# A change to a kernel

A Trainium2 kernel in Tile for eight cores. Each change is traced through the code before it is run; then its result is given, and at the end why.

## The inputs

From the reference program:

~~~python
kernel_name = 'mk_flamingo_gated_d1_seqx_r2_3557a7'
~~~

The reference program's inputs, by name, type and shape, before any split over the cores:

~~~text
x: bfloat16 [16, 512, 512]
ctx_1024: bfloat16 [16, 512, 512]
g_xattn: bfloat16 [1]
g_ffn: bfloat16 [1]
L0_xattn_Wq: bfloat16 [512, 1024]
L0_xattn_Wk: bfloat16 [512, 1024]
L0_xattn_Wv: bfloat16 [512, 1024]
L0_xattn_Wo: bfloat16 [1024, 512]
L0_ffn_W_r: bfloat16 [512, 512]
L0_ffn_W_k: bfloat16 [512, 512]
L0_ffn_W_v: bfloat16 [512, 512]
L0_ffn_mu_r: bfloat16 [512]
L0_ffn_mu_k: bfloat16 [512]
~~~

## The kernel

This version passes the check below.

~~~python
from concourse import mybir
import concourse.bass as bass
from concourse.libnrt import PhysicalAddress, get_dma_mask_from_physical, logical_to_physical_core_id
F32 = mybir.dt.float32
BF = mybir.dt.bfloat16
I32 = mybir.dt.int32
AF = mybir.ActivationFunctionType
ALU = mybir.AluOpType
B = 2
S = 512
D = 512
H = 16
NP = 8
VW = 66
EPS = 1e-5
CLAMP = 60.0
def input_shard_spec():
    ax = ("core_a", "core_b", "hbm")
    return {"x": (ax, None, None), "ctx_1024": (ax, None, None)}
def kernel(tc, ins, outs):
    nc = tc.nc
    out = outs[0]
    x_d, c_d = ins["x"], ins["ctx_1024"]
    groups = [list(range(8))]
    with (
        tc.sbuf_pool(name="const", bufs=1) as cst,
        tc.sbuf_pool(name="work", bufs=2) as wk,
        tc.sbuf_pool(name="recv", bufs=1) as rp,
        tc.psum_pool(name="ps_s", bufs=2) as ps_s,
        tc.psum_pool(name="ps_m", bufs=2) as ps_m,
        tc.psum_pool(name="ps_o", bufs=1) as ps_o,
        tc.psum_pool(name="ps_t", bufs=1) as ps_t,
    ):
        x_sb = [cst.tile([128, 4, D], BF, name=f"x{b}") for b in range(B)]
        c_sb = [wk.tile([128, 4, D], BF, name="raw", bufs=3) for b in range(B)]
        wq = cst.tile([128, 4, 1024], BF, name="wq")
        wk_ = cst.tile([128, 4, 1024], BF, name="wk_")
        wv = cst.tile([128, 4, 1024], BF, name="wv")
        wo = cst.tile([128, 8, D], BF, name="wo")
        wfrT = cst.tile([128, 4, 4, 128], BF, name="wfrT")
        wfkT = cst.tile([128, 4, 4, 128], BF, name="wfkT")
        wfvT = cst.tile([128, 4, 4, 128], BF, name="wfvT")
        def load_act(dst, src, b, lo=0, hi=4):
            nc.sync.dma_start(out=dst[:, lo:hi, :],
                              in_=src[b].rearrange("(t p) d -> p t d", p=128)[:, lo:hi, :])
        def load_w(dst, name, lo=None, hi=None):
            src = ins[name].rearrange("(c p) n -> p c n", p=128)
            if lo is None:
                nc.sync.dma_start(out=dst[:], in_=src)
            else:
                nc.sync.dma_start(out=dst[:, :, lo:hi], in_=src[:, :, lo:hi])
        load_act(c_sb[0], c_d, 0, 0, 2)
        load_act(c_sb[0], c_d, 0, 2, 4)
        load_w(wk_, "L0_xattn_Wk", 0, 256)
        load_act(x_sb[0], x_d, 0)
        load_w(wk_, "L0_xattn_Wk", 256, 512)
        load_w(wq, "L0_xattn_Wq", 0, 512)
        load_w(wv, "L0_xattn_Wv", 0, 512)
        load_w(wk_, "L0_xattn_Wk", 512, 1024)
        load_w(wq, "L0_xattn_Wq", 512, 1024)
        load_w(wv, "L0_xattn_Wv", 512, 1024)
        mu = cst.tile([128, 2, 4], BF, name="mu")
        g_raw = cst.tile([128, 2], BF, name="g_raw")
        wfk = wk.tile([128, 4, D], BF, name="raw", bufs=3)
        load_w(wfk, "L0_ffn_W_k")
        load_act(c_sb[1], c_d, 1)
        load_act(x_sb[1], x_d, 1)
        load_w(wo, "L0_xattn_Wo")
        nc.sync.dma_start(out=mu[:, 0, :], in_=ins["L0_ffn_mu_r"].rearrange("(c p) -> p c", p=128))
        nc.sync.dma_start(out=mu[:, 1, :], in_=ins["L0_ffn_mu_k"].rearrange("(c p) -> p c", p=128))
        nc.sync.dma_start(out=g_raw[:, 0:1], in_=ins["g_xattn"][:].partition_broadcast(128))
        nc.sync.dma_start(out=g_raw[:, 1:2], in_=ins["g_ffn"][:].partition_broadcast(128))
        wfr = wk.tile([128, 4, D], BF, name="raw", bufs=3)
        load_w(wfr, "L0_ffn_W_r")
        wfv = wk.tile([128, 4, D], BF, name="raw", bufs=3)
        load_w(wfv, "L0_ffn_W_v")
        ident = cst.tile([128, 128], BF, name="ident")
        nc.gpsimd.memset(ident[:], 1.0)
        nc.gpsimd.affine_select(ident[:], ident[:], [[-1, 128]], ALU.is_equal, 0.0,
                                base=0, channel_multiplier=1)
        vaug = [cst.tile([128, 4, H, VW], BF, name=f"vaug{b}") for b in range(B)]
        nc.gpsimd.memset(vaug[0][:, :, :, 64:66], 1.0)
        band = cst.tile([128, 2, 384], BF, name="band")
        nc.gpsimd.memset(band[:], 8.0 * CLAMP)
        for lo, sgn in ((0, -1), (256, 1)):
            blk = band[:, :, lo:lo + 128]
            nc.gpsimd.affine_select(blk, blk, [[0, 2], [sgn, 128]], ALU.is_ge, -16384.0,
                                    base=0, channel_multiplier=-sgn)
        nc.gpsimd.memset(vaug[1][:, :, :, 64:66], 1.0)
        every = [rp.tile([128, 7, D], BF, name=f"every{i}") for i in range(4)]
        for e in every:
            nc.gpsimd.memset(e[:].rearrange("p r d -> p (r d)").bitcast(F32), 0.0)
        mub = cst.tile([128, 2, 4, 128], BF, name="mub")
        gt = cst.tile([128, 2], F32, name="gt")
        rcs = cst.tile([128, 32, 4], F32, name="rcs")
        def small_consts():
            nc.gpsimd.tensor_copy(mub[:], mu[:].unsqueeze(3).to_broadcast([128, 2, 4, 128]))
            nc.scalar.activation(gt[:], g_raw[:], AF.Tanh)
            nc.vector.tensor_scalar(gt[:, 1:2], gt[:, 1:2], 0.5, None, ALU.mult)
        def rstd_ops(var, n, res):
            h = wk.tile([128, n], F32, name=f"nv{n}", bufs=3)
            y = wk.tile([128, n], F32, name=f"ny{n}", bufs=4)
            q = wk.tile([128, n], F32, name=f"nq{n}", bufs=3)
            res.append(y)
            yield nc.vector.tensor_scalar(h[:], var, 0.5, 0.5 * EPS, ALU.mult, ALU.add)
            yield nc.vector.tensor_scalar(y[:].bitcast(I32), h[:].bitcast(I32), -0.5, float(0x5F3759DF - 0x400000),
                                          ALU.mult, ALU.add)
            for _ in range(2):
                if n == 1:
                    yield nc.vector.scalar_tensor_tensor(q[:], y[:], y[:], h[:], ALU.mult, ALU.mult)
                else:
                    yield nc.vector.tensor_tensor(q[:], y[:], y[:], ALU.mult)
                    yield nc.vector.tensor_tensor(q[:], q[:], h[:], ALU.mult)
                yield nc.vector.scalar_tensor_tensor(y[:], q[:], 1.5, y[:], ALU.subtract, ALU.mult)
        def transpose_block(dst, src, on_act=False):
            pt = ps_t.tile([128, 512], BF, name="pt")
            for c in range(4):
                nc.tensor.transpose(pt[:, c * 128:(c + 1) * 128], src[:, c * 128:(c + 1) * 128], ident[:])
            res = pt[:, 0:512].rearrange("p (c t) -> p c t", c=4)
            if on_act:
                nc.scalar.activation(dst, res, AF.Copy)
            else:
                nc.vector.tensor_copy(dst, res)
        def stats(mv, src):
            st = wk.tile([128, 6], F32, name="st")
            nc.vector.bn_stats(st[:], src)
            nc.vector.bn_aggr(mv, st[:])
        cT = [None] * B
        xnT = [None] * B
        def flip_many(dst, srcs, pt, act, scale=None):
            for k, src in enumerate(srcs):
                for c in range(4):
                    o = k * 512 + c * 128
                    nc.tensor.transpose(pt[:, o:o + 128], src[:, c * 128:(c + 1) * 128], ident[:])
            n = len(srcs)
            res = pt.rearrange("p (t c q) -> p t c q", t=n, c=4)
            if act:
                nc.scalar.activation(dst[:, 0:act], res[:, 0:act], AF.Copy, scale=1.0 if scale is None else scale)
            if act < n:
                nc.vector.tensor_copy(dst[:, act:n], res[:, act:n])
        def flip_pair(dst, srcs, act, scale=None):
            pt = ps_m.tile([128, 512], F32, name="pm")[:].bitcast(BF)
            flip_many(dst, srcs, pt, act, scale)
        def prep_c(b, t):
            if cT[b] is None:
                cT[b] = wk.tile([128, 4, 4, 128], BF, name="cT")
            flip_pair(cT[b][:, t:t + 2], [c_sb[b][:, t + k, :] for k in range(2)], 2)
        mv4 = {}
        def prep_x_ops(b, t, g=2):
            mv = wk.tile([128, g, 2], F32, name=f"mv{g}", bufs=2)
            sts = []
            for k in range(g):
                st = wk.tile([128, 6], F32, name="st", bufs=4)
                yield nc.vector.bn_stats(st[:], x_sb[b][:, t + k, :])
                sts.append(st)
            for k in range(g):
                yield nc.vector.bn_aggr(mv[:, k, :], sts[k][:])
            res = []
            for k in range(0, g, 2):
                mvs[b, t + k] = (mv[:, k:k + 2, :], res, k)
            yield from rstd_ops(mv[:, :, 1], g, res)
        mvs = {}
        def norm_x_ops(b, t):
            mv, (rs,), o = mvs[b, t]
            xn = wk.tile([128, 2, D], BF, name="xn2")
            mvs[b, t] = xn
            for k in range(2):
                yield nc.vector.tensor_scalar(xn[:, k, :], x_sb[b][:, t + k, :], mv[:, k, 0:1], rs[:, o + k:o + k + 1],
                                              ALU.subtract, ALU.mult)
        def prep_x(b, t, act=1):
            if xnT[b] is None:
                xnT[b] = wk.tile([128, 4, 4, 128], BF, name="xnT")
            xn = mvs.pop((b, t))
            flip_pair(xnT[b][:, t:t + 2], [xn[:, k, :] for k in range(2)], act)
        def transpose_weight(raw, dst, t, scale=None):
            flip_pair(dst[:, t:t + 2], [raw[:, t + k, :] for k in range(2)], 2, scale)
        def proj_v(b, t, n):
            pm = ps_m.tile([128, 512], F32, name="pm")
            for c in range(4):
                nc.tensor.matmul(pm[:], lhsT=cT[b][:, t, c, :],
                                 rhs=wv[:, c, n * 512:(n + 1) * 512], start=c == 0, stop=c == 3)
            nc.scalar.activation(vaug[b][:, t, n * 8:(n + 1) * 8, 0:64],
                                 pm[:].rearrange("p (h d) -> p h d", h=8), AF.Copy)
        kT, qT = {}, {}
        def proj(dst, nm, w, src, b, p):
            pm = ps_m.tile([128, 512], F32, name="pm")
            for c in range(4):
                nc.tensor.matmul(pm[:].rearrange("p (t q) -> p t q", t=4), lhsT=w[:, c, p * 128:(p + 1) * 128],
                                 rhs=src[b][:, :, c, :],
                                 start=c == 0, stop=c == 3)
            t = wk.tile([128, S], BF, name=nm, bufs=12)
            nc.scalar.activation(t[:], pm[:], AF.Copy)
            dst[b, p] = t
        def proj_k(b, p):
            proj(kT, "kT", wk_, cT, b, p)
        def proj_q(b, p):
            proj(qT, "qT", wq, xnT, b, p)
        def kblocks(i):
            return [j for j in (i - 1, i, i + 1) if 0 <= j < 4]
        def scores(b, i, p):
            js = kblocks(i)
            w = 128 * len(js)
            k, q = kT[b, p], qT[b, p]
            sp = ps_s.tile([128, 2, 512], F32, name="sp")
            for n, j in enumerate(js):
                for h in range(2):
                    nc.tensor.matmul(sp[:, h, n * 128:(n + 1) * 128],
                                     lhsT=k[64 * h:64 * h + 64, j * 128:(j + 1) * 128],
                                     rhs=q[64 * h:64 * h + 64, i * 128:(i + 1) * 128], start=True, stop=True)
            return sp
        def clamp(b, i, p, sp):
            w = 128 * len(kblocks(i))
            sc = wk.tile([128, 2, 384], F32, name="sc", bufs=3)
            off = 128 if i == 0 else 0
            nc.vector.scalar_tensor_tensor(sc[:, :, 0:w], sp[:, :, 0:w], -8.0 * CLAMP,
                                           band[:, :, off:off + w], ALU.max, ALU.min)
            return sc
        def expo(b, i, p, sc):
            w = 128 * len(kblocks(i))
            PT = wk.tile([128, 2, 384], BF, name="PT", bufs=4)
            nc.scalar.activation(PT[:, :, 0:w], sc[:, :, 0:w], AF.Exp, scale=0.125)
            return PT
        ons, pos, ots = {}, {}, {}
        def attend(b, i, p, PT):
            js = kblocks(i)
            r = b * 4 + i
            if p == 0:
                ons[r] = wk.tile([128, 1024], BF, name="on", bufs=2)
            if p % 2 == 0:
                pos[r] = ps_o.tile([128, 4, 65], F32, name="po")
            po = pos[r]
            for h in range(2):
                for n, j in enumerate(js):
                    nc.tensor.matmul(po[:, 2 * (p % 2) + h, :], lhsT=PT[:, h, n * 128:(n + 1) * 128],
                                     rhs=vaug[b][:, j, 2 * p + h, 0:65],
                                     start=n == 0, stop=n == len(js) - 1)
        def recip(b, i, p):
            r = b * 4 + i
            nc.vector.reciprocal(rcs[:, r * 4 + p // 2, :].unsqueeze(2), pos[r][:, :, 64:65])
        def scale(b, i, p):
            r = b * 4 + i
            g = p // 2
            rc = rcs[:, r * 4 + g, :].unsqueeze(2)
            nc.vector.tensor_tensor(ons[r][:, g * 256:(g + 1) * 256].rearrange("p (h d) -> p h d", h=4),
                                    pos[r][:, :, 0:64], rc.to_broadcast([128, 4, 64]), ALU.mult)
        def flip_on(r, half):
            if half == 0:
                ots[r] = wk.tile([128, 8, 128], BF, name="ot", bufs=2)
            transpose_block(ots[r][:, 4 * half:4 * half + 4, :], ons[r][:, 512 * half:512 * half + 512], on_act=True)
        x1s = {}
        x2T = {}
        mixed, kss, sgs = {}, {}, {}
        def out_proj(b, t, part=(0, 8)):
            r = b * 4 + t
            if part[0] == 0:
                pms[r] = ps_m.tile([128, 512], F32, name="pm")
            for p in range(*part):
                nc.tensor.matmul(pms[r][:], lhsT=ots[r][:, p, :], rhs=wo[:, p, :],
                                 start=p == 0, stop=p == NP - 1)
        pms, xns = {}, {}
        def norm2_ops(b, t):
            r = b * 4 + t
            x1 = wk.tile([128, D], F32, name="x1", bufs=3)
            x1s[r] = x1
            yield nc.vector.scalar_tensor_tensor(x1[:], pms.pop(r)[:], gt[:, 0:1], x_sb[b][:, t, :], ALU.mult, ALU.add)
            st = wk.tile([128, 6], F32, name="st", bufs=4)
            yield nc.vector.bn_stats(st[:], x1[:])
            mv = wk.tile([128, 2], F32, name="mv1", bufs=4)
            yield nc.vector.bn_aggr(mv[:], st[:])
            res = []
            yield from rstd_ops(mv[:, 1:2], 1, res)
            xn = wk.tile([128, D], BF, name="xn", bufs=2)
            xns[r] = xn
            yield nc.vector.tensor_scalar(xn[:], x1[:], mv[:, 0:1], res[0][:], ALU.subtract, ALU.mult)
        def turn(b, t):
            r = b * 4 + t
            x2 = wk.tile([128, 4, 130], BF, name="x2T", bufs=2)
            if t == 0:
                nc.gpsimd.memset(x2[:, :, 0:2], 0.0)
            else:
                nc.vector.tensor_copy(x2[:, :, 0:2], x2T[r - 1][:, :, 128:130])
            transpose_block(x2[:, :, 2:130], xns.pop(r)[:], on_act=True)
            x2T[r] = x2
        def mix_ops(b, t):
            r = b * 4 + t
            cur = x2T[r][:, :, 2:130]
            prv = x2T[r][:, :, 1:129]
            df = wk.tile([128, 4, 128], BF, name="df", bufs=2)
            yield nc.vector.tensor_tensor(df[:], cur, prv, ALU.subtract)
            xr = wk.tile([128, 4, 128], BF, name="xr", bufs=2)
            xk = wk.tile([128, 4, 128], BF, name="xk", bufs=2)
            if r >= 6:
                yield nc.vector.tensor_tensor(xk[:], df[:], mub[:, 1], ALU.mult)
                yield nc.vector.tensor_tensor(xk[:], xk[:], prv, ALU.add)
            else:
                nc.gpsimd.tensor_tensor(xk[:], df[:], mub[:, 1], ALU.mult)
                nc.gpsimd.tensor_tensor(xk[:], xk[:], prv, ALU.add)
            nc.gpsimd.tensor_tensor(xr[:], df[:], mub[:, 0], ALU.mult)
            nc.gpsimd.tensor_tensor(xr[:], xr[:], prv, ALU.add)
            mixed[r] = (xr, xk)
        def ffn_k(b, t):
            xr, xk = mixed[b * 4 + t]
            pk = ps_m.tile([128, 512], F32, name="pm")
            for n in range(4):
                for c in range(4):
                    nc.tensor.matmul(pk[:, n * 128:(n + 1) * 128], lhsT=wfkT[:, n, c, :],
                                     rhs=xk[:, c, :], start=c == 0, stop=c == 3)
            ks = wk.tile([128, 512], BF, name="ks")
            ka = wk.tile([128, 512], F32, name="ka", bufs=1)
            if b * 4 + t == 7:
                nc.scalar.activation(ka[:, 0:256], pk[:, 0:256], AF.Relu)
                nc.vector.tensor_scalar(ka[:, 256:512], pk[:, 256:512], 0.0, None, ALU.max)
                nc.scalar.activation(ks[:, 0:256], ka[:, 0:256], AF.Square)
                nc.vector.tensor_tensor(ks[:, 256:512], ka[:, 256:512], ka[:, 256:512], ALU.mult)
            else:
                nc.scalar.activation(ka[:], pk[:], AF.Relu)
                nc.scalar.activation(ks[:], ka[:], AF.Square)
            kss[b * 4 + t] = ks
        def ffn_r(b, t):
            xr, xk = mixed[b * 4 + t]
            pr = ps_m.tile([128, 512], F32, name="pm")
            for c in range(4):
                nc.tensor.matmul(pr[:].rearrange("p (t q) -> p t q", t=4), lhsT=xr[:, c, :], rhs=wfrT[:, :, c, :],
                                 start=c == 0, stop=c == 3)
            sg = wk.tile([128, D], F32, name="sg")
            nc.scalar.activation(sg[:], pr[:], AF.Tanh, scale=0.5)
            sgs[b * 4 + t] = sg
        def ffn_v(b, t):
            ks = kss.pop(b * 4 + t)
            pv = ps_m.tile([128, 512], F32, name="pm")
            for c in range(4):
                nc.tensor.matmul(pv[:].rearrange("p (t q) -> p t q", t=4), lhsT=ks[:, c * 128:(c + 1) * 128],
                                 rhs=wfvT[:, :, c, :], start=c == 0, stop=c == 3)
            pms[b * 4 + t] = pv
        def finish_ops(b, t):
            sg, pv = sgs.pop(b * 4 + t), pms.pop(b * 4 + t)
            yield nc.vector.scalar_tensor_tensor(sg[:], sg[:], 1.0, pv[:], ALU.add, ALU.mult)
            y = wk.tile([128, D], BF, name="y")
            ys[b * 4 + t] = y
            (nc.vector if b * 4 + t == 7 else nc.gpsimd).tensor_tensor(y[:], sg[:], x1s[b * 4 + t][:], ALU.add)
        ys = {}
        outv = out.rearrange("(r b) s d -> b s r d", r=8)
        def gather(cc, b, t, y):
            rows = slice(t * 128, (t + 1) * 128)
            nc.sync.dma_start(out=outv[b, rows, 0, :], in_=y[:])
            for arm in tc.SwitchCoreId([mybir.EngineType.Pool], n=256):
                first = arm.logical - arm.logical % 8
                phys = [logical_to_physical_core_id(first + r, arm.node_id_4, trn_type="TRN2") for r in range(8)]
                masks = [get_dma_mask_from_physical(p, phys[0]) for p in phys]
                r = arm.logical % 8
                if r:
                    to = PhysicalAddress.from_phys(phys[0])
                    cc.remote_dma(every[t][:, r - 1, :], y[:], remote_sem=cc.sems[t], pid=to.pnc,
                                  routing_id=to.rid, dma_engine_mask=masks[r])
                else:
                    if t == 0:
                        cc.wait_entry_barrier(synchronizes=[e[:] for e in every])
                    inc = sum(bin(m).count("1") for m in masks[1:])
                    cc.wait_inc(cc.sems[t], inc, acquire=[every[t][:]])
            nc.sync.dma_start(out=outv[b, rows, 1:8, :], in_=every[t][:])
        def gathers():
            for b in range(B):
                yield
                with tc.collective(replica_groups=groups, shared_outs=[e[:] for e in every], sems=4,
                                   stream=f"post{b}") as cc:
                    for t in range(4):
                        if t:
                            yield
                        gather(cc, b, t, ys.pop(b * 4 + t))
            yield
        gath = gathers()
        next(gath)
        NU = 64
        units = [(r // 4, r % 4, p) for r in range(8) for p in range(NP)]
        Z, M, ends = {}, {}, set()
        def put(where, n, *fs):
            where.setdefault(n, []).extend(fs)
        def micro(n, gen, plan):
            for k, count in enumerate(plan):
                put(M, n + k, *[lambda: next(gen, None)] * count)
        def warm(k):
            pt = ps_t.tile([128, 512], BF, name="pt")
            for _ in range(k):
                nc.tensor.transpose(pt[:, 0:128], ident[:], ident[:])
        L = lambda f, *a: (lambda: f(*a))
        K, Q, V = (lambda b, p: L(proj_k, b, p)), (lambda b, p: L(proj_q, b, p)), (lambda b, t, h: L(proj_v, b, t, h))
        W = lambda raw, dst, t: L(transpose_weight, raw, dst, t, gt[:, 1:2] if raw is wfv else None)
        plan = {
            0: (Q(0, 2), Q(0, 3), K(0, 4), Q(0, 4)),
            1: (K(0, 5), Q(0, 5), V(0, 0, 1)),
            2: (K(0, 6), Q(0, 6), K(0, 7), Q(0, 7)),
            3: (V(0, 1, 1), V(0, 2, 0), L(prep_c, 1, 0), L(prep_c, 1, 2)),
            4: (V(0, 2, 1), L(prep_x, 1, 0), L(prep_x, 1, 2), W(wfk, wfkT, 0), small_consts),
            5: (W(wfk, wfkT, 2), K(1, 0), Q(1, 0)),
            6: (V(0, 3, 0), W(wfr, wfrT, 0)),
            7: (V(0, 3, 1), W(wfr, wfrT, 2), K(1, 1)),
            8: (W(wfv, wfvT, 0), W(wfv, wfvT, 2), Q(1, 1), K(1, 2), Q(1, 2)),
            9: (K(1, 3), Q(1, 3)),
            12: (K(1, 4), Q(1, 4)),
            13: (K(1, 5), Q(1, 5), V(1, 0, 0)),
            14: (V(1, 1, 0),),
            15: (K(1, 6),),
            16: (Q(1, 6), K(1, 7)),
            17: (Q(1, 7), V(1, 0, 1)),
            18: (V(1, 1, 1),),
            19: (V(1, 2, 0),),
            20: (V(1, 2, 1),),
            23: (V(1, 3, 0),),
            24: (V(1, 3, 1),),
        }
        for d, work in plan.items():
            put(Z, d, *work)
        micro(1, prep_x_ops(1, 0), (12,))
        micro(2, norm_x_ops(1, 0), (2,))
        micro(2, prep_x_ops(1, 2), (12,))
        micro(3, norm_x_ops(1, 2), (2,))
        for r in range(8):
            b, t = r // 4, r % 4
            n = 4 * r
            Z.setdefault(n + 3, []).insert(1, L(flip_on, r, 0))
            if r < 7:
                put(Z, n + 5, L(flip_on, r, 1))
                put(Z, n + 6, L(out_proj, b, t))
                micro(n + 7, norm2_ops(b, t), (5, 5))
                if r < 6:
                    Z.setdefault(n + 9, []).insert(0, L(turn, b, t))
                    micro(n + 10, mix_ops(b, t), (4,))
                    Z.setdefault(n + 11, []).extend([L(ffn_k, b, t), L(ffn_r, b, t)])
                    put(Z, n + 12, L(ffn_v, b, t))
                    micro(n + 13, finish_ops(b, t), (2,))
                    ends.add(n + 13)
                else:
                    put(Z, 32, L(turn, b, t))
                    micro(33, mix_ops(b, t), (4,))
                    put(Z, 33, L(ffn_k, b, t), L(ffn_r, b, t), L(ffn_v, b, t))
                    micro(34, finish_ops(b, t), (2,))
                    ends.add(34)
            else:
                put(Z, 32, L(out_proj, b, t, (0, 4)), L(flip_on, r, 1), L(out_proj, b, t, (4, 8)))
                micro(33, norm2_ops(b, t), (11,))
                put(Z, 33, L(turn, b, t), L(warm, 20))
                micro(34, mix_ops(b, t), (4,))
                put(Z, 34, L(ffn_k, b, t), L(ffn_r, b, t), L(ffn_v, b, t))
                micro(35, finish_ops(b, t), (2,))
                ends.add(35)
        E = mybir.EngineType
        with tc.manual_schedule(engines={E.PE, E.Activation, E.DVE, E.Pool}):
            warm(24)
            cT[0] = wk.tile([128, 4, 4, 128], BF, name="cT")
            for t in (0, 2):
                pt = ps_s.tile([128, 2, 512], F32, name="sp")[:, 0, :].bitcast(BF)
                flip_many(cT[0][:, t:t + 2], [c_sb[0][:, t + k, :] for k in range(2)], pt, 2 - t)
            for _ in prep_x_ops(0, 0, 4):
                pass
            for t in (0, 2):
                for _ in norm_x_ops(0, t):
                    pass
            for p in range(4):
                proj_k(0, p)
            proj_v(0, 0, 0)
            proj_v(0, 1, 0)
            prep_x(0, 0, 2)
            prep_x(0, 2, 0)
            proj_q(0, 0)
            proj_q(0, 1)
            PTs = {}
            for d in range(max(ends) + 1):
                now = units[2 * d:2 * d + 2]
                prev = units[2 * d - 2:2 * d] if d else []
                sps = [scores(*u) for u in now]
                todo = list(Z.get(d, ()))
                small = list(M.get(d, ()))
                def one():
                    if small:
                        small.pop(0)()
                scs = []
                for u, sp in zip(now, sps):
                    scs.append(clamp(*u, sp))
                    one()
                if now:
                    PTs[now[0]] = expo(*now[0], scs[0])
                while small and not now:
                    one()
                if todo:
                    todo.pop(0)()
                for u in prev:
                    attend(*u, PTs.pop(u))
                if prev:
                    recip(*prev[1])
                    one()
                    scale(*prev[1])
                while small:
                    one()
                if now:
                    PTs[now[1]] = expo(*now[1], scs[1])
                for f in todo:
                    f()
                if d in ends:
                    next(gath)
~~~

## The check

Each version is built for the chip and then run in the instruction-level simulator with its race detector on. The run must end, and the outputs must be finite and agree with the reference within bounds. A version can fail by a data race, a semaphore race, a deadlock, NaN or inf, wrong values, a read of memory that it has not written, or a refusal by the build. The simulator fills memory that was never written with NaN and refuses most reads of bytes that still belong to an earlier tile. Tile gives a tile its slot at its first write; tiles of one tag take their slots in the order in which the code first writes them, while other ready work may be reordered; a deadlock over slots is found when the kernel is built.

## Change 1, to the kernel above

~~~diff
--- before.py
+++ after.py
@@ -14,6 +14,7 @@
 VW = 66
 EPS = 1e-5
 CLAMP = 60.0
+SUM_LO, SUM_HI = 1e18, 1e25
 def input_shard_spec():
     ax = ("core_a", "core_b", "hbm")
     return {"x": (ax, None, None), "ctx_1024": (ax, None, None)}
@@ -90,6 +91,10 @@
         every = [rp.tile([128, 7, D], BF, name=f"every{i}") for i in range(4)]
         for e in every:
             nc.gpsimd.memset(e[:].rearrange("p r d -> p (r d)").bitcast(F32), 0.0)
+        ones = cst.tile([128, 128], BF, name="ones")
+        nc.gpsimd.memset(ones[:], 1.0)
+        flags = cst.tile([128, 8, 4], F32, name="flags")
+        flag = cst.tile([128, 1], I32, name="flag")
         mub = cst.tile([128, 2, 4, 128], BF, name="mub")
         gt = cst.tile([128, 2], F32, name="gt")
         rcs = cst.tile([128, 32, 4], F32, name="rcs")
@@ -358,14 +363,32 @@
                     inc = sum(bin(m).count("1") for m in masks[1:])
                     cc.wait_inc(cc.sems[t], inc, acquire=[every[t][:]])
             nc.sync.dma_start(out=outv[b, rows, 1:8, :], in_=every[t][:])
+        mine = cst.tile([128, 4], F32, name="mine")
+        def check_sums():
+            ext = wk.tile([128, 2], F32, name="ext", bufs=1)
+            sums = rcs[:].rearrange("p a b -> p (a b)")
+            nc.vector.tensor_reduce(ext[:, 0:1], sums, mybir.AxisListType.X, ALU.max)
+            nc.vector.tensor_reduce(ext[:, 1:2], sums, mybir.AxisListType.X, ALU.min)
+            nc.vector.tensor_scalar(ext[:, 0:1], ext[:, 0:1], 1.0 / SUM_LO, None, ALU.is_gt)
+            bad = wk.tile([128, 1], BF, name="bad", bufs=1)
+            nc.vector.scalar_tensor_tensor(bad[:], ext[:, 1:2], 1.0 / SUM_HI, ext[:, 0:1], ALU.is_lt, ALU.add)
+            cnt = ps_s.tile([128, 2, 512], F32, name="sp")
+            nc.tensor.matmul(cnt[:, 0, 0:1], lhsT=ones[:], rhs=bad[:], start=True, stop=True)
+            nc.vector.tensor_copy(mine[:], cnt[:, 0, 0:1].to_broadcast([128, 4]))
+        def share_flag(cc):
+            cc.remote_dma_broadcast_einops(flags[:], mine[:], remote_sem=cc.sems[4], repeat="R p f -> S p R f")
+            cc.wait_inc(cc.sems[4], 16, acquire=[flags[:]])
         def gathers():
             for b in range(B):
                 yield
-                with tc.collective(replica_groups=groups, shared_outs=[e[:] for e in every], sems=4,
+                shared = [e[:] for e in every] + ([flags[:]] if b else [])
+                with tc.collective(replica_groups=groups, shared_outs=shared, sems=4 + b,
                                    stream=f"post{b}") as cc:
                     for t in range(4):
                         if t:
                             yield
+                        if b and t == 3:
+                            share_flag(cc)
                         gather(cc, b, t, ys.pop(b * 4 + t))
             yield
         gath = gathers()
@@ -437,6 +460,7 @@
                     ends.add(34)
             else:
                 put(Z, 32, L(out_proj, b, t, (0, 4)), L(flip_on, r, 1), L(out_proj, b, t, (4, 8)))
+                put(Z, 32, check_sums)
                 micro(33, norm2_ops(b, t), (11,))
                 put(Z, 33, L(turn, b, t), L(warm, 20))
                 micro(34, mix_ops(b, t), (4,))
@@ -497,3 +521,84 @@
                     f()
                 if d in ends:
                     next(gath)
+        worst = wk.tile([128, 1], F32, name="worst", bufs=1)
+        nc.vector.tensor_reduce(worst[:], flags[:], mybir.AxisListType.XY, ALU.max)
+        nc.vector.tensor_copy(flag[:], worst[:])
+        again = nc.values_load(flag[0:1, 0:1], min_val=0, max_val=256)
+        def true_max_scores(b, i, p):
+            js = kblocks(i)
+            w = 128 * len(js)
+            k, q = kT[b, p], qT[b, p]
+            sp = ps_s.tile([128, 2, 512], F32, name="sp")
+            for h in range(2):
+                nc.tensor.matmul(sp[:, h, 0:w], lhsT=q[64 * h:64 * h + 64, i * 128:(i + 1) * 128],
+                                 rhs=k[64 * h:64 * h + 64, js[0] * 128:js[0] * 128 + w], start=True, stop=True)
+            sc = wk.tile([128, 2, 384], F32, name="sc", bufs=3)
+            nc.vector.tensor_copy(sc[:, :, 0:w], sp[:, :, 0:w])
+            for j, sgn in ((i - 1, 1), (i + 1, -1)):
+                if 0 <= j < 4:
+                    lo = 0 if j < i else w - 128
+                    blk = sc[:, :, lo:lo + 128]
+                    nc.gpsimd.affine_select(blk, blk, [[0, 2], [sgn, 128]], ALU.is_ge, -3e38,
+                                            base=0, channel_multiplier=-sgn)
+            mx = wk.tile([128, 2], F32, name="mx", bufs=1)
+            nc.vector.tensor_reduce(mx[:], sc[:, :, 0:w], mybir.AxisListType.X, ALU.max)
+            nc.vector.tensor_scalar(mx[:], mx[:], -0.125, None, ALU.mult)
+            P = wk.tile([128, 2, 384], BF, name="PT", bufs=4)
+            PT = wk.tile([128, 2, 384], BF, name="PT", bufs=4)
+            for h in range(2):
+                nc.scalar.activation(P[:, h, 0:w], sc[:, h, 0:w], AF.Exp, bias=mx[:, h:h + 1], scale=0.125)
+                pt = ps_t.tile([128, 512], BF, name="pt")
+                for n in range(len(js)):
+                    nc.tensor.transpose(pt[:, n * 128:(n + 1) * 128], P[:, h, n * 128:(n + 1) * 128], ident[:])
+                nc.vector.tensor_copy(PT[:, h, 0:w], pt[:, 0:w])
+            return PT
+        def drain(ops):
+            for _ in ops:
+                pass
+        def all_again():
+            for b in range(B):
+                cT[b] = xnT[b] = None
+                raw = wk.tile([128, 4, D], BF, name="raw", bufs=3)
+                load_act(raw, c_d, b)
+                c_sb[b] = raw
+                for t in (0, 2):
+                    prep_c(b, t)
+                    drain(prep_x_ops(b, t))
+                    drain(norm_x_ops(b, t))
+                    prep_x(b, t)
+                for p in range(NP):
+                    proj_k(b, p)
+                    proj_q(b, p)
+                for t in range(4):
+                    r = b * 4 + t
+                    for p in range(NP):
+                        attend(b, t, p, true_max_scores(b, t, p))
+                        if p % 2:
+                            recip(b, t, p)
+                            scale(b, t, p)
+                    flip_on(r, 0)
+                    flip_on(r, 1)
+                    out_proj(b, t)
+                    drain(norm2_ops(b, t))
+                    turn(b, t)
+                    drain(mix_ops(b, t))
+                    ffn_k(b, t)
+                    ffn_r(b, t)
+                    ffn_v(b, t)
+                    drain(finish_ops(b, t))
+                    y = ys.pop(r)
+                    rows = slice(t * 128, (t + 1) * 128)
+                    for half in range(2):
+                        cols = slice(half * 256, half * 256 + 256)
+                        part = wk.tile([128, 4, 128], BF, name="df", bufs=2)[:, 0:2, :].rearrange("p a b -> p (a b)")
+                        nc.vector.tensor_copy(part, y[:, cols])
+                        wide = wk.tile([128, 4, D], BF, name="raw", bufs=3)
+                        got = wide[:].rearrange("p a d -> p (a d)").rearrange("p (r d) -> p r d", r=8)
+                        with tc.collective(replica_groups=groups, shared_outs=[got], sems=1) as cc:
+                            cc.remote_dma_broadcast_einops(got, part, remote_sem=cc.sems[0],
+                                                           repeat="R p f -> S p R f")
+                            cc.wait_inc(cc.sems[0], 16, acquire=[got])
+                        nc.sync.dma_start(out=outv[b, rows, :, cols], in_=got)
+        with tc.If(again > 0):
+            all_again()
~~~

### Trace

1. The diff, hunk by hunk.
 - Constants: `SUM_LO, SUM_HI = 1e18, 1e25`.
 - Const pool: `ones` [128,128] BF, `flags` [128,8,4] F32, `flag` [128,1] I32. Only `ones` is memset.
 - `mine` [128,4] F32. `check_sums` reads `rcs` and uses tags `ext`, `bad` and one `sp` PSUM tile. `share_flag` uses `cc.sems[4]`.
 - The second collective gets `flags` as a shared out and `sems=5`. `share_flag` runs before the gather of b=1, t=3.
 - `check_sums` is appended to `Z[32]`.
 - After the schedule: `worst`, `flag`, `values_load`, `true_max_scores`, `all_again` under `tc.If(again > 0)`. Tags reused: `sp`, `sc`, `PT`, `pt`, `raw`, `df`; new tag `mx`.

2. Does the branch run? `rcs` holds reciprocals of softmax sums. Ordinary scores give sums far below 1e18, so max(1/sum) > 1e-18 and `ext[:,0:1]` is 1. The second test, min < 1e-25, is 0, so `bad` is 1 per partition. If the inputs are ordinary, the branch is taken on every core. Both paths therefore have to be right.

3. Is `rcs` complete at `check_sums`? Units 62 and 63 are `prev` at d=32. The loop pops one item of `Z[32]` first. Is that item `check_sums`? r=5 has n=20 and puts `ffn_v` in `Z[32]` at n+12, ahead of r=6 and r=7. `recip(*prev[1])` then writes index 7*4+3=31, and the rest of `todo` follows. All 32 columns of four are written by then.

4. Count and load. `ones.T @ bad` puts the sum over 128 partitions in every row. `bad` is at most 2, exact in BF, so the total is at most 256, equal to `max_val=256`. PSUM is read by VectorE with one PSUM input, and both matmul operands are BF in SBUF. `sp` is free at d=32 because `now` is empty, so no score tile is first written there.

5. Flag exchange. `mine` is written at d=32 and sent at d=35. `flags` is [p, R, f] = [128,8,4] and `mine` is [p, f], matching `"R p f -> S p R f"`. Is `flags` read unwritten? The reduce follows `cc.wait_inc(cc.sems[4], 16, acquire=[flags[:]])`, and eight ranks fill all eight slots. That 16 is the full count for eight senders rests on unprinted lines of the broadcast; the fallback uses the same count for the same call. No earlier tile occupied `flags`, which has its own const slot.

6. Can the wait deadlock? Each core broadcasts before it waits. Core 0 has earlier waits on `sems[0..2]`, met by sends the others make at t=0..2, before their own flag wait. The sends for t=3 come after the flag exchange on all cores. No cycle results. `gathers` is advanced once plus eight times, so both collectives are closed before the branch. Since `flags` is identical everywhere, all cores take the same branch and the collectives inside it match up.

7. SBUF in bytes per partition, padded to 32. Const: x 8192, three weights 24576, wo 8192, three FFN weights 12288, ident 256, vaug 16896, band 1536, mub 2048, rcs 512, three small 96: 74592. `every`: 28672. Work: raw 12288, cT+xnT 16384, xn2 4096, kT+qT 24576, sc 9216, PT 6144, on+ot 8192, x1 6144, xn 2048, x2T 2112, df+xr+xk 6144, ks 2048, ka 2048, sg 4096, y 2048, nv/ny/nq 960, st 128, mv 256: 108928. Sum: 212192.
 New: ones 256, flags 128, flag 32, mine 32, ext, bad, worst and mx 32 each: 576. Total 212768. The Trainium skill's SBUF page gives 224−16 ≈ 208 KiB, which is 212992. It fits with little left, provided nothing unseen reserves more. PSUM stays at 4+2+1+1 = 8 banks, since no tag is new.

8. `true_max_scores`. The output is [query, key]. For i=0, js=[0,1], w=256; for i=1, w=384; for i=3, js=[2,3], w=256. Each h writes `sp[:, h, 0:w]`, at most 1536 bytes in its own 2 KiB bank. Do the row tiles at 0–63 and 64–127 collide? The PSUM page forbids different row tiles in one bank; `[128, 2, 512]` F32 separates them.

9. Mask. For j=i-1, sgn=1 and multiplier −1 keep key−query ≥ 0. The original band kept p−q ≥ 0 with p the key: the same condition, axes swapped. For j=i+1, query−key ≥ 0 is kept, also equal. `lo` is 0 or w−128: for i=0 it is 128, the block of j=1. Does −3e38 overflow? Scaled by 0.125 it is −3.75e37; exp gives 0. The diagonal block is always unmasked, so the maximum is finite and the sum is about 1 or more.

10. `P` to `PT`. The bias is −max/8 and the scale 0.125, matching out = func(scale·in+bias). The transpose takes BF to a BF `pt`, blocks of 128 even elements. `attend` then reads `PT[:, h, n*128...]` as [key, query], as before.

11. State reused by the fallback. `vaug`, weights, `gt`, `mub` and `x_sb` are const and still intact. `c_sb[b]` was in `raw` and its slot went to FFN weights, so stale reading is a question; `load_act(raw, c_d, b)` reloads it and rebinds. `cT` and `xnT` are set to None. `mvs`, `ys` and `pms` are refilled before each pop; `norm_x_ops` finds one `res` entry with offset 0.

12. Slots. kT takes 8 of 12 for b=0; for b=1 the fifth new tile needs kT[0,0], whose last reader stands earlier in the code. PT goes P, PT, P, PT in four slots: both of a pair are finished by `attend`. `po` has one slot, released by `scale` before the next even p. `raw` rotates among three with `wide`; each `wide` is read out by the following DMA. `df` rotates in two. Nothing waits on a later write.

13. Fallback exchange. `part` is 2×128=256 columns; `got` is 2048 elements as [128,8,256]; the target `outv[b, rows, :, cols]` is [128,8,256]. Two halves cover 512 columns. Could a peer write into a `raw` slot still being stored? `shared_outs=[got]` ties the collective to that slot's reuse; its internal handshake is not printed. Output rows are written twice, by `gather` and again here. The SP queue does not order these two DMAs' writes by itself, so this rests on Tile's tracked dependency for the output.

14. Weighing. No shape, count or mask fails. The riskiest accesses are remote writes into `got`, closed by `shared_outs=[got]` with `cc.wait_inc(cc.sems[0], 16, acquire=[got])`, and the narrow space margin. Remaining doubt lies in collectives inside `tc.If`, whose builder rules are not printed. The forecast is a pass, with the recomputed output agreeing.

Verdict before the run: it passes the check (chance of passing: 66 in 100).

### Result

The version passed the check.

## Why change 1 passed

A near version deadlocked:

~~~text
concourse.bass_interp.DeadlockException: Deadlock detected!
Tile pm_3797 (needed by I-3798, InstMatmult from kernel.py::376) is waiting for a slot of tag 'pm' (without tag= or offset=, a tile's tag is its name) of pool 'ps_m' (bufs=2); all of that tag's slots are held by pm_3752, pm_3776.
If the tiles on a line above must be live at the same time, raise bufs= for their tag or give some of them another tag.
Core 0, ins I-3799, InstTensorCopy from kernel.py::377 deadlocked waiting for instruction I-3798, InstMatmult from kernel.py::376 to complete in instruction I-3799
[cut]
~~~

From that version to this one:

~~~diff
--- before.py
+++ after.py
@@ -373,7 +373,7 @@
             bad = wk.tile([128, 1], BF, name="bad", bufs=1)
             nc.vector.scalar_tensor_tensor(bad[:], ext[:, 1:2], 1.0 / SUM_HI, ext[:, 0:1], ALU.is_lt, ALU.add)
-            pm = ps_m.tile([128, 512], F32, name="pm")
-            nc.tensor.matmul(pm[:, 0:1], lhsT=ones[:], rhs=bad[:], start=True, stop=True)
-            nc.vector.tensor_copy(mine[:], pm[:, 0:1].to_broadcast([128, 4]))
+            cnt = ps_s.tile([128, 2, 512], F32, name="sp")
+            nc.tensor.matmul(cnt[:, 0, 0:1], lhsT=ones[:], rhs=bad[:], start=True, stop=True)
+            nc.vector.tensor_copy(mine[:], cnt[:, 0, 0:1].to_broadcast([128, 4]))
         def share_flag(cc):
             cc.remote_dma_broadcast_einops(flags[:], mine[:], remote_sem=cc.sems[4], repeat="R p f -> S p R f")
~~~

The place most easily broken was the PSUM slot for the count in `check_sums`. It runs last in `Z[32]`, after `ffn_v` for r=5 and `out_proj` for r=7. Each leaves a `pm` tile unread: `finish_ops` and `norm2_ops` consume them from `M[33]`. `ps_m` has `bufs=2`, so both slots are taken.

The near version asked for a third `pm`. The message says the matmul I-3798 needs a slot while pm_3752 and pm_3776 hold them, and the DVE copy I-3799 waits for I-3798; by the order of first writes in the code those two are the tiles of `ffn_v` and `out_proj`, which it does not name. DVE is listed in `manual_schedule`, which explains the cycle: the copy into `mine` stands before the d=33 reads that would free a slot.

Here `cnt = ps_s.tile([128, 2, 512], F32, name="sp")` takes a slot of `ps_s` instead. Its last score tiles come from d=31, where both `clamp` calls read them; at d=32 `now` is empty. The slots are therefore released by earlier DVE work. The rule, from code and message: on an engine listed in `manual_schedule`, a reader that has to free a tile's slot must precede that engine's work waiting on the tile.

On a chip. No chip run of this version is shown, and a pass in the simulator leaves that open.

The trace in hindsight. Step 4 decided it, though thinly: it noted that no score tile is written at d=32, but not that both d=31 `clamp` calls had already read theirs, nor that both `pm` slots were full.

Step 6 is false in "Core 0 has earlier waits" and "come after the flag exchange on all cores". By default `cc.wait_inc` executes nothing and holds no engine; later uses of the acquired buffers wait.

Step 5 left the 16 to unprinted lines; a pushing broadcast adds 2 per sender, 8 × 2 = 16. Step 7's sums recount to 212768, just under the page's ≈208 KiB, and the build accepted the space. Steps 13 and 14 leaned on an unprinted handshake and builder rules; the pass settles the build. Whether the fallback ran is not printed.

To carry over. When a PSUM tile is added inside a manually ordered schedule, list the unread tiles of its tag at that point, and check that every reader freeing a slot stands before the instruction that waits for it.
